# A change to a kernel

A Trainium2 kernel in raw Bass. Each change is traced through the code before it is run; then its result is given, and at the end why.

## The inputs

From the reference program:

~~~python
kernel_name = 'mk_recurrent_d1_jaxref_r8_f075e5'
~~~

The reference program's inputs, by name, type and shape:

~~~text
L0_attn_x: float32 [2, 1024, 128]
L0_attn_W_in: float32 [384, 128]
L0_attn_conv_w: float32 [192, 4]
L0_attn_conv_b: float32 [192]
L0_attn_W_gates: float32 [384, 192]
L0_attn_b_gates: float32 [384]
L0_attn_forget_base: float32 [192]
L0_attn_W_out: float32 [128, 192]
L0_ffn_Wqkv: float32 [6, 128, 3072]
L0_ffn_q_scale: float32 [6, 64]
L0_ffn_k_scale: float32 [6, 64]
L0_ffn_Wo: float32 [6, 1024, 128]
L0_ffn_ln_g: float32 [6, 128]
L0_ffn_ln_b: float32 [6, 128]
L0_ffn_W1: float32 [6, 128, 682]
L0_ffn_b1: float32 [6, 682]
L0_ffn_W2: float32 [6, 341, 128]
L0_ffn_b2: float32 [6, 128]
~~~

## The kernel

This version passes the check below. Parts that the changes do not touch are left out, as marked.

~~~python
import math
from contextlib import ExitStack
import numpy as np
import concourse.bass as bass
# ... lines 5 to 10 stand in the diff
P = 128
B, SEQ, DIM = 2, 1024, 128
TILES = SEQ // P
HIDDEN, CONV_K = 192, 4
HID_LO, HID_HI = P, HIDDEN - P
DEPTH, HEADS, DH, WINDOW = 6, 16, 64, 32
INNER = HEADS * DH
HP = HEADS // 2
# ... lines 19 to 21 left out
MASKED = -1e30
LN_EPS = 1e-5
NORM_FLOOR_SQ = 1e-24
STEPS = DEPTH * TILES
LOOP = 6
DRAIN = 5
COLS = 512
SM_G, SM_B, SM_B2, SM_VAL, SM_GATE = 0, 1, 2, 3, 6
SMALL = 9
def valid(step):
    return not isinstance(step, int) or 0 <= step < STEPS
def valid(step):
    return not isinstance(step, int) or 0 <= step < STEPS
# ... lines 35 to 66 left out
def fill(order, i, what):
# ... lines 68 to 70 left out
    full = order(LOOP)
# ... lines 72 to 75 left out
def build(nc, a):
    with ExitStack() as ctx:
        def sb(name, shape, dt=F32):
            return ctx.enter_context(nc.sbuf_tensor(name, shape, dt))
        def sem(name):
            return ctx.enter_context(nc.semaphore(name))
        x = sb("x", [P, B, 1 + SEQ])
        xmid = sb("xmid", [P, B, 1 + SEQ])
# ... lines 84 to 91 left out
def recurrent_branch(nc, a, x, branch, ident, eps_col, s_const, w):
    with ExitStack() as ctx:
        def sb(name, shape, dt=F32):
            return ctx.enter_context(nc.sbuf_tensor(name, shape, dt))
        def sem(name):
            return ctx.enter_context(nc.semaphore(name))
# ... lines 98 to 141 left out
        with nc.Block() as block:
            @block.sync
            def _(sp):
# ... lines 145 to 157 left out
                sp.dma_start(w.rot[:, :, :], a["rot"]).then_inc(w.consts, 16)
                sp.dma_start(w.scales[:, :, :].rearrange("p l d -> p (l d)"), a["scales"].partition_broadcast(P)).then_inc(w.consts, 16)
                sp.dma_start(w.mask[:, :, :], a["mask"]).then_inc(w.consts, 16)
                sp.dma_start(w.first[:, :, :], a["first"]).then_inc(w.consts, 16)
                w.load_first(sp)
            @block.gpsimd
            def _(pool):
                nc.gpsimd.memset(eps_col[:, :], LN_EPS).then_inc(s_set, 1)
                nc.gpsimd.memset(one_col[:, :], 1e-6).then_inc(s_set, 1)
                nc.gpsimd.memset(xh[:, :, 0:CONV_K - 1], 0.0).then_inc(s_set, 1)
                nc.gpsimd.memset(x[:, :, 0:1], 0.0).then_inc(s_set, 1)
# ... lines 169 to 174 stand in the diff
                for t in range(NT):
                    dve.wait_ge(s_x[t // PART], 16)
                    v.bn_stats(stats[:, t, :], xt[:, t, :]).then_inc(s_st, 1)
# ... lines 178 to 181 left out
                v.tensor_scalar(ve[:, :], mv[:, :, 1], LN_EPS, None, ALU.add).then_inc(s_ve, 1)
                dve.wait_ge(s_y0, 1)
                v.tensor_tensor(nw[:, :], rstd[:, :], rstd[:, :], ALU.mult).then_inc(s_nw, 1)
                dve.wait_ge(s_nw, 1)
                v.tensor_tensor(nw[:, :], nw[:, :], ve[:, :], ALU.mult).then_inc(s_nw, 1)
                dve.wait_ge(s_nw, 2)
                v.tensor_scalar(nw[:, :], nw[:, :], -0.5, 1.5, ALU.mult, ALU.add).then_inc(s_nw, 1)
                dve.wait_ge(s_nw, 3)
                v.tensor_tensor(rstd[:, :], rstd[:, :], nw[:, :], ALU.mult).then_inc(s_nw, 1)
                dve.wait_ge(s_nw, 4)
                for t in range(NT):
                    v.tensor_scalar(xt[:, t, :], xt[:, t, :], mv[:, t, 0:1], rstd[:, t:t + 1],
                                    ALU.subtract, ALU.mult).then_inc(s_xn, 1)
# ... lines 195 to 255 left out
            def _(act):
# ... lines 257 to 291 left out
            def _(pe):
                mm = nc.tensor.matmul
# ... lines 294 to 308 left out
                def from_y(c0, b):
                    hi = slice(HID_HI * b, HID_HI * (b + 1))
                    for half in range(2):
                        cols = slice(half * COLS, (half + 1) * COLS)
# ... lines 313 to 329 left out
                for b in range(B):
                    pe.wait_ge(s_i, 3)
                    pe.wait_ge(s_h, 4 + 2 * b)
                    hi = slice(HID_HI * b, HID_HI * (b + 1))
                    for half in range(2):
                        cols = slice(half * COLS, (half + 1) * COLS)
                        mm(ps[:, 2 * b + half, :], wo_lo[:, :], gate[:, b, cols], start=True, stop=False)
                        m = mm(ps[:, 2 * b + half, :], wo_hi[hi, :], gate[hi, 2, cols], start=False, stop=True)
# ... lines 338 to 340 left out
def layer_tiles(nc, ctx, a, xmid):
    def sb(name, shape, dt=F32):
        return ctx.enter_context(nc.sbuf_tensor(name, shape, dt))
    def sem(name):
        return ctx.enter_context(nc.semaphore(name))
# ... lines 346 to 352 stand in the diff
    w.ln_gb = sb("ln_gb", [P, SM_B2])
    w.b2 = sb("b2", [P, 2])
# ... lines 355 to 362 stand in the diff
    w.v_own = per_stream("v_own", [P, INNER])
    w.v_back = per_stream("v_back", [P, INNER])
    w.qbd = sb("qbd", [P, HP, 4, 2, WINDOW])
# ... lines 366 to 377 stand in the diff
        sp.dma_start(w.ln_gb[:, :], a["small"][l, :, 0:SM_B2]).then_inc(w.gb_in, 16)
    def load_w1(sp, l):
        sp.dma_start(w.w1[:, :], a["W1"][l, :, :]).then_inc(w.w1_in, 16)
    def load_b1(sp, l):
        sp.dma_start(w.b1[:, :], a["small"][l, :, SM_VAL:SMALL]).then_inc(w.w1_in, 16)
    def load_w2(sp, l):
        sp.dma_start(w.w2[:, 0:2, :], a["W2"][l, 0:2 * P, :].rearrange("(c p) n -> p c n", p=P)).then_inc(w.w2_in, 16)
        sp.dma_start(w.w2[0:FF - 2 * P, 2, :], a["W2"][l, 2 * P:FF, :]).then_inc(w.w2_in, 16)
# ... lines 386 to 399 stand in the diff
            g.memset(w.v_own[b][:, :], 0.0)
            g.memset(w.v_back[b][:, :], 0.0)
        g.memset(w.qbd[:, :, :, :, :], 0.0)
        g.memset(w.pbd[:, :, :, :, :, :], 0.0)
        g.memset(xmid[:, :, 0:1], 0.0)
        g.memset(w.ones[:, :], 1.0)
# ... lines 406 to 412 stand in the diff
        def sb(name, shape, dt=F32):
            return ctx.enter_context(nc.sbuf_tensor(name, shape, dt))
        def sem(name):
# ... lines 416 to 425 stand in the diff
        t2 = sb("t2", [P, 2 * INNER])
        qkr = per_stream("qkr", [P, 2 * INNER])
        v_new = per_stream("v_new", [P, INNER])
        pr = per_stream("pr", [P, HP, 2, 2 * WINDOW])
        rmax, rsum, rrec = (per_stream(n, [P, 2 * HP]) for n in ("rmax", "rsum", "rrec"))
        oT = sb("oT", [P, HP, 2, 2 * WINDOW])
        fx, fc, fsq, fxn, diag = (sb(n, [P, B, P]) for n in ("fx", "fc", "fsq", "fxn", "diag"))
        hid = sb("hid", [P, len(FF_CHUNKS), B, P])
        ps_qn = [ctx.enter_context(nc.psum_tensor(f"ps_qn{i}", [P, COLS], F32)) for i in range(2)]
        ps_tr = [ctx.enter_context(nc.psum_tensor(f"ps_tr{i}", [P, COLS], F32)) for i in range(2)]
        ps_s = ctx.enter_context(nc.psum_tensor("ps_s", [P, HP, 2, 2 * WINDOW], F32))
# ... lines 437 to 451 stand in the diff
        s_full, s_read = sem("scores_filled"), sem("scores_read")
        max_ready, shifted, exp_ready, sum_ready, rec_ready, probs_ready = map(streams, (
            "max_ready", "shifted", "exp_ready", "sum_ready", "rec_ready", "probs_ready"))
        fx_ready, diag_ready, fxn_ready, gel_ready = map(sem, (
            "fx_ready", "diag_ready", "fxn_ready", "gelu_ready"))
        NEWTON = 11
        def layer_of(step):
            return step // TILES
        def cols(step, lead):
# ... lines 461 to 466 stand in the diff
        def wait_fill(eng, sems, order, i, what):
            if exists(order, i, what):
                bank, n = fill(order, i, what)
                eng.wait_ge(sems[bank], n)
        def ring_free(eng, done, bank, count):
# ... lines 472 to 486 stand in the diff
                def move_v(i, b):
                    j = i - 1
                    if not valid(j):
                        return
                    if isinstance(j, int) and j == 0:
                        sp.wait_ge(cleared, 1)
                    else:
                        wait_fill(sp, pv_full, pv_order, i, ("pv", b, 1))
                    sp.dma_start(v_back[b][0:WINDOW, :], v_own[b][P - WINDOW:P, :]).then_inc(v_carried[b], 16)
                    wait_fill(sp, qn_done, qn_order, j, ("qkv", b, 5))
                    sp.dma_start(v_back[b][WINDOW:P, :], v_new[b][0:P - WINDOW, :]).then_inc(v_moved[b], 16)
                    sp.wait_ge(v_carried[b], (j + 1) * 16)
                    sp.dma_start(v_own[b][:, :], v_new[b][:, :]).then_inc(v_moved[b], 16)
                def load_next_wqkv(l):
                    i = l * TILES + TILES - 1
                    wait_fill(sp, qn_full, qn_order, i, ("qkv", 1, 1))
# ... lines 503 to 510 stand in the diff
                    again = 0 < l < DEPTH
                    for b in range(B):
# ... lines 513 to 525 left out
                    if again:
                        wait_fill(sp, qn_full, qn_order, i + 3, ("up", 2))
# ... lines 528 to 548 left out
                    else:
                        move_v(i + TILES - 1, 1)
            @block.tensor
            def _(pe):
                mm, tr = nc.tensor.matmul, nc.tensor.transpose
                def flat(t):
                    return t[:, :, :].rearrange("p b t -> p (b t)")
                def next_bank(i, what):
                    bank, n = fill(qn_order, i, what)
                    ring_free(pe, qn_done, bank, n)
                    return bank
                def qkv(i, b, chunks):
                    if not valid(i):
# ... lines 562 to 572 stand in the diff
                        return
                    pe.wait_ge(probs_ready[b], j + 1)
                    for f in range(2):
                        bank, n = fill(tr_order, i, ("probs", b, f))
                        ring_free(pe, tr_done, bank, n)
                        for m in range(4):
                            last = tr(ps_tr[bank][:, m * P:(m + 1) * P],
                                      pr[b][:, 4 * f + m, :, :].rearrange("p u k -> p (u k)"), ident[:, :])
                        last.then_inc(tr_full[bank], 1)
                def transpose_qk(i, b, k):
# ... lines 583 to 586 left out
                    for f in (2 * k, 2 * k + 1):
                        bank, n = fill(tr_order, i, ("qk", b, f))
                        ring_free(pe, tr_done, bank, n)
                        for m in range(4):
                            last = tr(ps_tr[bank][:, m * P:(m + 1) * P], qkr[b][:, (4 * f + m) * P:(4 * f + m + 1) * P],
                                      ident[:, :])
                        last.then_inc(tr_full[bank], 1)
                def scores(i, b):
# ... lines 595 to 599 left out
                    if b:
                        pe.wait_ge(s_read, 2 * j + 1)
                    else:
                        wait_prev(pe, s_read, 2 * j, j)
                    for hp in range(HP):
                        for u in range(2):
                            for odd in range(2):
                                w = 2 * u + odd
                                last = mm(ps_s[64 * odd:64 * odd + 64, hp, u, :],
# ... lines 609 to 611 left out
                def probs_v(i, b):
# ... lines 613 to 617 left out
                    for f in range(2):
# ... lines 619 to 621 left out
                        for m in range(8):
                            hp, odd = 4 * f + m // 2, m % 2
                            v = (v_own if odd else v_back)[b]
                            for h in range(2):
                                head = 2 * hp + h
                                last = mm(ps_pv[bank][DH * h:DH * (h + 1), m * DH:(m + 1) * DH], v[:, head * DH:(head + 1) * DH],
                                          pbd[:, hp, odd, h, :, :].rearrange("p u q -> p (u q)"), start=True, stop=True)
                        last.then_inc(pv_full[bank], 1)
                def out_projection(i, b):
# ... lines 631 to 635 left out
                    if valid(j):
# ... lines 637 to 639 left out
                        for hp in range(HP):
                            last = mm(ps_pv[bank][:, 0:P], wo[:, hp, :], oT[:, hp, :, :].rearrange("p a c -> p (a c)"),
                                      start=(hp == 0), stop=(hp == HP - 1))
                    if b == 0 and valid(m):
                        pe.wait_ge(w2_in, (layer_of(m) + 1) * 32)
                        wait_fill(pe, qn_done, qn_order, i - 1, ("up", 2))
                        for c, (r, w) in enumerate(FF_CHUNKS):
                            last = mm(ps_pv[bank][:, DOWN], w2[0:w, c, :], hid[0:w, c, :, :].rearrange("p b t -> p (b t)"),
                                      start=(c == 0), stop=(c == len(FF_CHUNKS) - 1))
                    if b == 0 and valid(n):
                        wait_fill(pe, qn_done, qn_order, i, "centre")
                        for s in range(B):
                            last = mm(ps_pv[bank][:, VAR + s:VAR + s + 1], fsq[:, s, :], mean_col[:, :], start=True, stop=True)
                    if b == 0 or not valid(n):
                        last.then_inc(pv_full[bank], 1)
                def ffn_broadcast(i):
# ... lines 656 to 660 left out
                    mm(ps_pv[bank][:, DOWN], ones[:, :], flat(diag), start=True, stop=True).then_inc(pv_full[bank], 1)
                def ffn_centre(i):
# ... lines 663 to 665 left out
                    pe.wait_ge(fx_ready, n + 1)
                    bank = next_bank(i, "centre")
                    mm(ps_qn[bank][:, 0:B * P], centre_w[:, :], flat(fx), start=True, stop=True).then_inc(qn_full[bank], 1)
                def ffn_up(i, c):
# ... lines 670 to 672 left out
                    if c == 0:
                        pe.wait_ge(w1_in, (layer_of(m) + 1) * 32)
                        pe.wait_ge(fxn_ready, m + 1)
                    r, w = FF_CHUNKS[c]
                    bank = next_bank(i, ("up", c))
# ... lines 678 to 684 stand in the diff
                    if b == 0:
                        ffn_centre(i)
                    qkv(i, b, (2, 3))
                    out_projection(i, b)
                    transpose_qk(i, b, 0)
                    if b == 0:
                        qkv(i, b, (4,))
                    else:
                        ffn_up(i, 0)
                    transpose_qk(i, b, 1)
                    if b == 0:
                        qkv(i, b, (5,))
                    else:
                        ffn_up(i, 1)
                    scores(i, b)
                    if b == 1:
                        qkv(i, b, (4, 5))
                        ffn_up(i, 2)
                        ffn_broadcast(i)
                pe.wait_ge(cleared, 1)
                pe.wait_ge(centre_ready, 1)
                steps(pe, half)
            @block.scalar
            def _(act):
# ... lines 709 to 711 left out
                def evac_probs(i, b):
# ... lines 713 to 717 left out
                    for k in range(2):
                        bank, n = fill(tr_order, i, ("probs", b, k))
                        act.wait_ge(tr_full[bank], n)
                        for u in range(2):
                            rows = slice(DH * u, DH * (u + 1))
                            last = f(pbd[rows, 4 * k:4 * k + 4, :, :, u, :].rearrange("p m a h q -> p (m a h) q"),
# ... lines 724 to 753 left out
                def evac_qk(i, b):
# ... lines 755 to 761 left out
                    for k in range(2):
                        bank, n = fill(tr_order, i, ("qk", b, k))
                        act.wait_ge(tr_full[bank], n)
                        for h in range(2):
                            rows = slice(DH * h, DH * (h + 1))
                            last = f(qbd[rows, 4 * k:4 * k + 4, :, h, :],
                                     ps_tr[bank][rows, :].rearrange("p (m w q) -> p m w q", m=4, w=4), ACT.Copy)
                        last.then_inc(tr_done[bank], 1)
                    act.wait_ge(k_carried[b], j + 1)
                    for k in range(2):
                        bank, n = fill(tr_order, i, ("qk", b, 2 + k))
                        act.wait_ge(tr_full[bank], n)
                        f(kT[b][:, 4 * k:4 * k + 4, WINDOW:],
                          ps_tr[bank][:, :].rearrange("p (m t) -> p m t", m=4), ACT.Copy).then_inc(tr_done[bank], 1)
# ... lines 776 to 780 left out
                def ffn_square(i):
# ... lines 782 to 785 left out
                    act.wait_ge(qn_full[bank], k)
# ... lines 787 to 791 left out
                    f(fsq[:, :, :].rearrange("p b t -> p (b t)"), ps_qn[bank][:, 0:B * P], ACT.Square).then_inc(qn_done[bank], 1)
                def ffn_gelu(i, c):
# ... lines 794 to 797 left out
                    act.wait_ge(qn_full[bank], k)
                    if c == 0 and not (isinstance(m, int) and m == 0):
                        wait_fill(act, pv_full, pv_order, i, ("out", 0))
# ... lines 801 to 807 stand in the diff
                    if b == 0:
                        ffn_square(i)
                    evac_qkv(i, b, (2, 3))
                    if b == 0:
# ... lines 812 to 824 stand in the diff
            def _(dve):
                v = nc.vector
                def shift_in(i, b):
                    if not valid(i):
# ... lines 829 to 836 stand in the diff
                    for c in (2, 3):
                        wait_fill(dve, qn_done, qn_order, s, ("qkv", b, c))
                    wait_prev(dve, newton[b], NEWTON * s, s)
                    v.tensor_reduce(ss[b][:, 0:2 * HEADS], sq[b][:, :].rearrange("p (h d) -> p h d", d=DH),
                                    AX.X, ALU.add).then_inc(ss_sum[b], 1)
                def floor(s, b):
                    if not valid(s):
                        return
                    dve.wait_ge(ss_sum[b], s + 1)
                    v.tensor_scalar(ss[b][:, 0:2 * HEADS], ss[b][:, 0:2 * HEADS], NORM_FLOOR_SQ, None,
                                    ALU.max).then_inc(ss_ready[b], 1)
                def sine(s, b, k):
# ... lines 849 to 855 left out
                    for c in (2 * k, 2 * k + 1):
                        wait_fill(dve, qn_done, qn_order, s, ("qkv", b, c))
                    part = slice(k * INNER, (k + 1) * INNER)
                    swapped = qk[b][:, part].rearrange("p (h s d) -> p h s d", s=2, d=DH // 2)[:, :, ::-1, :]
                    v.tensor_tensor(t2[:, part].rearrange("p (h s d) -> p h s d", s=2, d=DH // 2), swapped,
                                    tab[:, 2 * k + 1:2 * k + 2, :].rearrange("p o (s d) -> p o s d", s=2)
                                    .broadcast_to([P, HEADS, 2, DH // 2]), ALU.mult).then_inc(rotated[b], 1)
                def cosine(s, b, k):
# ... lines 864 to 867 left out
                    v.tensor_tensor(src, src, tab[:, 2 * k:2 * k + 1, :].broadcast_to([P, HEADS, DH]),
                                    ALU.mult).then_inc(rotated[b], 1)
                def inverse_root(s, b, n, k):
                    lo = 0 if valid(s) else 2 * HEADS
                    hi = 2 * HEADS + B if b == 0 and valid(n) else 2 * HEADS
# ... lines 873 to 875 left out
                    if k > 0:
                        dve.wait_ge(newton[b], NEWTON * s + k)
                    if k == 0:
                        if valid(s):
                            dve.wait_ge(ss_ready[b], s + 1)
# ... lines 881 to 885 left out
                    elif k == 1:
                        ins = v.tensor_scalar(y.bitcast(I32), y.bitcast(I32), -1.0, float(0x5f3759df), ALU.mult, ALU.add)
                    elif k % 3 == 2:
                        ins = v.tensor_tensor(t, y, y, ALU.mult)
                    elif k % 3 == 0:
                        ins = v.scalar_tensor_tensor(t, t, -0.5, w, ALU.mult, ALU.mult)
                    else:
                        ins = v.scalar_tensor_tensor(y, t, 1.5, y, ALU.add, ALU.mult)
                    ins.then_inc(newton[b], 1)
                def carry_k(i, b):
                    j = i - 1
                    if not valid(j):
# ... lines 898 to 904 stand in the diff
                    dve.wait_ge(s_full, 2 * j + b + 1)
# ... lines 906 to 912 stand in the diff
                    dve.wait_ge(s_read, 2 * j + b + 1)
                    v.tensor_reduce(rmax[b][:, :], pr[b][:, :, :, :].rearrange("p m u k -> p (m u) k"), AX.X,
                                    ALU.max).then_inc(max_ready[b], 1)
                def row_sums(j, b):
# ... lines 917 to 919 left out
                    v.tensor_reduce(rsum[b][:, :], pr[b][:, :, :, :].rearrange("p m u k -> p (m u) k"), AX.X,
                                    ALU.add).then_inc(sum_ready[b], 1)
# ... lines 922 to 931 left out
                def take_out0(i):
# ... lines 933 to 937 left out
                    if valid(n):
                        if not (isinstance(n, int) and n == 0):
                            dve.wait_ge(newton[0], NEWTON * i)
                        last = v.tensor_scalar(ss[0][:, 2 * HEADS:], ps_pv[bank][:, VAR:VAR + B], LN_EPS, None, ALU.add)
                    if valid(j):
                        last = residual(bank, j, 0)
                    if valid(m):
                        dve.wait_ge(b2_in, (layer_of(m) + 1) * 16)
                        last = v.scalar_tensor_tensor(x[:, :, cols(m, 1)],
                                                      ps_pv[bank][:, DOWN].rearrange("p (b t) -> p b t", b=B),
                                                      b2[:, 0:1], xmid[:, :, cols(m, 1)], ALU.add, ALU.add)
                    last.then_inc(pv_done[bank], 1)
                def take_out1(i):
# ... lines 951 to 955 left out
                    if valid(j):
                        last = residual(bank, j, 1)
                    if valid(m):
                        wait_fill(dve, qn_full, qn_order, i - 1, ("up", 2))
                        last = v.tensor_tensor(fxn[:, :, :].rearrange("p b t -> p (b t)"),
                                               fc[:, :, :].rearrange("p b t -> p (b t)"), ps_pv[bank][:, DOWN], ALU.mult)
                    last.then_inc(pv_done[bank], 1)
                    if valid(m):
                        dve.wait_ge(pv_done[bank], k)
                        dve.wait_ge(gb_in, (layer_of(m) + 1) * 16)
                        v.tensor_scalar(fxn[:, :, :], fxn[:, :, :], ln_gb[:, SM_G:SM_G + 1], ln_gb[:, SM_B:SM_B + 1],
                                        ALU.mult, ALU.add).then_inc(fxn_ready, 1)
                def ffn_shift(i):
                    n = i - 3
                    if not valid(n):
                        return
                    for b in range(B):
                        wait_fill(dve, pv_done, pv_order, i - 1, ("out", b))
                    if not (isinstance(n, int) and n == 0):
                        wait_fill(dve, qn_full, qn_order, i - 1, "centre")
                    v.tensor_copy(fx[0:64, :, :], xmid[0:64, :, cols(n, 1)])
                    v.tensor_copy(fx[64:P, :, :], xmid[64:P, :, cols(n, 0)]).then_inc(fx_ready, 1)
                def ffn_diag(i):
                    n = i - 3
                    if not valid(n):
                        return
                    dve.wait_ge(newton[0], NEWTON * (i + 1))
                    if not (isinstance(n, int) and n == 0):
                        wait_fill(dve, pv_full, pv_order, i - 1, ("out", 1))
                    for s in range(B):
                        last = v.tensor_scalar(diag[:, s, :], ident[:, :], rinv[0][:, 2 * HEADS + s:2 * HEADS + s + 1], None,
                                               ALU.mult)
                    last.then_inc(diag_ready, 1)
                def ffn_gate(i, c):
# ... lines 990 to 992 left out
                    w = FF_CHUNKS[c][1]
                    bank, k = fill(qn_order, i, ("up", c))
                    dve.wait_ge(gel_ready, 3 * m + c + 1)
# ... lines 996 to 1002 stand in the diff
                    s, j = i - 1, i - 2
                    take_out1(i)
                    carry_k(i, 0)
                    masked(j, 1)
                    ffn_shift(i)
                    maxima(j, 1)
                    sine(s, 1, 0)
                    square_sums(s, 1)
                    cosine(s, 1, 0)
                    floor(s, 1)
                    sine(s, 1, 1)
                    root(0)
                    row_sums(j, 1)
                    root(1)
# ... lines 1017 to 1025 stand in the diff
                    s, j = i, i - 1
                    take_out0(i)
                    carry_k(i, 1)
                    masked(j, 0)
                    maxima(j, 0)
                    sine(s, 0, 0)
                    square_sums(s, 0)
                    cosine(s, 0, 0)
                    floor(s, 0)
                    sine(s, 0, 1)
                    root(0)
                    row_sums(j, 0)
                    root(1)
# ... lines 1039 to 1059 stand in the diff
            def _(pool):
                g = nc.gpsimd
                def tables(i):
# ... lines 1063 to 1065 left out
                    g.tensor_tensor(tab[:, :, :].rearrange("p k d -> p (k d)").unsqueeze(1),
                                    rot[:, at(i), :], scales[:, bass.ds(layer_of(i), 1), :],
                                    ALU.mult).then_inc(tab_ready, 1)
                def add(s, b, k):
# ... lines 1070 to 1074 left out
                    part = slice(k * INNER, (k + 1) * INNER)
                    g.tensor_tensor(qkr[b][:, part], qk[b][:, part], t2[:, part], ALU.add).then_inc(added[b], 1)
                def scale(s, b, k):
                    if not valid(s):
                        return
                    if k == 0:
                        pool.wait_ge(newton[b], NEWTON * (s + 1))
                    pool.wait_ge(added[b], 2 * s + k + 1)
                    part = qkr[b][:, k * INNER:(k + 1) * INNER].rearrange("p (h d) -> p h d", d=DH)
                    g.tensor_tensor(part, part, rinv[b][:, k * HEADS:(k + 1) * HEADS].unsqueeze(2)
                                    .broadcast_to([P, HEADS, DH]), ALU.mult).then_inc(qk_ready[b], 1)
                def less_max(j, b):
# ... lines 1087 to 1089 left out
                    rows = pr[b][:, :, :, :].rearrange("p m u k -> p (m u) k")
                    g.tensor_tensor(rows, rows, rmax[b][:, :].unsqueeze(2).broadcast_to([P, 2 * HP, 2 * WINDOW]),
                                    ALU.subtract).then_inc(shifted[b], 1)
                def scale_probs(j, b):
                    if not valid(j):
                        return
                    pool.wait_ge(rec_ready[b], j + 1)
# ... lines 1097 to 1103 stand in the diff
                    less_max(j, other)
                    add(s, other, 0)
                    scale_probs(j, other)
                    add(s, other, 1)
                    scale(s, other, 0)
                    scale(s, other, 1)
                pool.wait_ge(consts, 64)
                steps(pool, half)
def combine(nc, a, x, branch, ident):
    with ExitStack() as ctx:
        def sem(name):
            return ctx.enter_context(nc.semaphore(name))
# ... lines 1116 to 1120 left out
        xin_in, sig_ready, silu_ready, prod_ready, tr_full, sum_ready, out_sent = map(sem, (
            "c_input", "c_sigmoid", "c_silu", "c_product", "c_transposed", "c_sum", "c_out"))
        QUARTERS = 4
        def quarter(t, q, lead=0):
            return t[:, q // 2, lead + (q % 2) * COLS:lead + (q % 2 + 1) * COLS]
        with nc.Block() as block:
            @block.sync
            def _(sp):
# ... lines 1129 to 1137 left out
            def _(act):
# ... lines 1139 to 1141 left out
            def _(dve):
                v = nc.vector
                def add_input(q):
                    dve.wait_ge(xin_in, 16 * QUARTERS)
                    dve.wait_ge(tr_full, q + 1)
                    v.tensor_tensor(out[:, 4 * q:4 * q + 4, :].rearrange("p t d -> p (t d)"), ps[:, q, :],
                                    xin[:, 4 * q:4 * q + 4, :].rearrange("p t d -> p (t d)"), ALU.add).then_inc(sum_ready, 1)
                for q in range(QUARTERS):
                    dve.wait_ge(sig_ready, q + 1)
                    v.tensor_tensor(quarter(sig, q), quarter(sig, q), quarter(x, q, 1), ALU.mult).then_inc(silu_ready, 1)
                    dve.wait_ge(silu_ready, q + 1)
                    v.tensor_tensor(quarter(sig, q), quarter(sig, q), quarter(branch, q), ALU.mult).then_inc(prod_ready, 1)
# ... lines 1154 to 1157 left out
            def _(pe):
# ... lines 1159 to 1165 left out
def rotary_constants():
    f = np.float32
    half = np.arange(0, DH, 2, dtype=f)
    inv_freq = (f(1.0) / np.power(f(10000.0), half / f(DH))).astype(f)
    t = np.arange(SEQ, dtype=f)
    freqs = (t[:, None] * inv_freq[None, :]).astype(f)
    base = ((half + f(0.4 * DH)) / f(1.4 * DH)).astype(f)
    power = ((t - f(SEQ // 2)) / f(WINDOW // 2)).astype(f)
    scale = np.power(base[None, :], power[:, None]).astype(f)
    cos, sin, inv = np.cos(freqs), np.sin(freqs), (f(1.0) / scale)
    parts = []
    for s in (scale, inv):
        c, n = cos * s, sin * s
        parts += [c, c, -n, n]
# ... lines 1180 to 1195 stand in the diff
    import concourse.bacc as bacc
    from concourse.bass_utils import run_bass_kernel_spmd
    def arr(v):
        return np.ascontiguousarray(v)
    by_channel = np.stack([*np.asarray(L0_attn_conv_w).T, np.asarray(L0_attn_conv_b),
                           *np.asarray(L0_attn_b_gates).reshape(2, HIDDEN), np.asarray(L0_attn_forget_base)], 1)
    rec_par = np.stack([by_channel[0:HID_LO], np.concatenate([by_channel[HID_LO:], by_channel[HID_LO:]])], 1)
    qs, ks = np.asarray(L0_ffn_q_scale), np.asarray(L0_ffn_k_scale)
    swap = np.r_[DH // 2:DH, 0:DH // 2]
    scales = np.concatenate([qs, qs[:, swap], ks, ks[:, swap]], 1).reshape(-1)
    small = np.zeros((DEPTH, P, SMALL), np.float32)
    small[:, :, SM_G], small[:, :, SM_B], small[:, :, SM_B2] = np.asarray(L0_ffn_ln_g), np.asarray(L0_ffn_ln_b), np.asarray(L0_ffn_b2)
    b1 = np.asarray(L0_ffn_b1)
# ... lines 1209 to 1215 stand in the diff
        "w_out_t": arr(np.asarray(L0_attn_W_out).T), "rec_par": arr(rec_par), "Wqkv": arr(L0_ffn_Wqkv), "Wo": arr(L0_ffn_Wo),
        "W1": arr(L0_ffn_W1), "W2": arr(L0_ffn_W2), "scales": arr(scales), "small": small,
        "rot": rotary_constants(), "mask": mask_constants(), "first": first, "ident": np.eye(P, dtype=np.float32),
# ... lines 1219 to 1225 left out
~~~

## The check

Each version is built for the chip and then run in the instruction-level simulator with its race detector on. The run must end, and the outputs must be finite and agree with the reference within bounds. A version can fail by a data race, a semaphore race, a deadlock, NaN or inf, wrong values, a read of memory that it has not written, or a refusal by the build. The simulator fills memory that was never written with NaN and refuses most reads of bytes that still belong to an earlier tile.

## Change 1, to the kernel above

~~~diff
--- before.py
+++ after.py
@@ -5,6 +5,7 @@
 from concourse import mybir
 F32 = mybir.dt.float32
 I32 = mybir.dt.int32
+F32R = mybir.dt.float32r
 ALU = mybir.AluOpType
 ACT = mybir.ActivationFunctionType
 AX = mybir.AxisListType
@@ -169,6 +170,9 @@
                 w.clear(nc.gpsimd)
                 pool.wait_ge(s_const, 16)
                 nc.gpsimd.tensor_scalar(w.centre_w[:, :], ident[:, :], -1.0 / DIM, None, ALU.add).then_inc(w.centre_ready, 1)
+                for part in range(3):
+                    w.split_high(nc.gpsimd.tensor_copy, pool, 0, part)
+                    w.split_low(nc.gpsimd, pool, 0, part)
             @block.vector
             def _(dve):
                 v = nc.vector
@@ -346,7 +350,8 @@
     def per_stream(name, shape):
         return [sb(f"{name}{b}", shape) for b in range(B)]
     w = LayerTiles()
-    w.wqkv = sb("wqkv", [P, 3 * INNER])
+    w.w_raw = sb("w_raw", [P, INNER])
+    w.w_hi, w.w_lo = sb("w_hi", [P, 3 * INNER], F32R), sb("w_lo", [P, 3 * INNER], F32R)
     w.wo = sb("wo", [P, HP, DIM])
     w.w1 = sb("w1", [P, 2 * FF])
     w.w2 = sb("w2", [P, len(FF_CHUNKS), DIM])
@@ -355,8 +360,8 @@
     w.b1 = sb("b1", [P, SMALL - SM_VAL])
     w.rot = sb("rot", [P, TILES, 4 * DH])
     w.scales = sb("scales", [P, DEPTH, 4 * DH])
-    w.mask = sb("mask", [P, TILES, P])
-    w.first = sb("first", [P, TILES, WINDOW])
+    w.mask = sb("mask", [P, 2, P])
+    w.first = sb("first", [P, 2, WINDOW])
     w.centre_w = sb("centre_w", [P, P])
     w.mean_col = sb("mean_col", [P, 1])
     w.ones = sb("ones", [P, P])
@@ -366,12 +371,20 @@
     w.kT = per_stream("kT", [P, HP, WINDOW + P])
     w.pbd = sb("pbd", [P, HP, 2, 2, 2, WINDOW])
     w.consts, w.cleared, w.centre_ready = sem("consts_loaded"), sem("cleared"), sem("centre_w_ready")
-    w.wqkv_in = [sem(f"w{n}_loaded") for n in "qkv"]
+    w.wqkv_in, w.hi_ready, w.lo_ready = [[sem(f"w{n}_{what}") for n in "qkv"] for what in ("loaded", "high", "low")]
     w.wo_in, w.gb_in, w.w1_in, w.w2_in, w.b2_in = map(sem, (
         "wo_loaded", "ln_gb_loaded", "w1_loaded", "w2_loaded", "b2_loaded"))
     def load_wqkv(sp, l, part):
         c = slice(part * INNER, (part + 1) * INNER)
-        sp.dma_start(w.wqkv[:, c], a["Wqkv"][l, :, c]).then_inc(w.wqkv_in[part], 16)
+        sp.dma_start(w.w_raw[:, :], a["Wqkv"][l, :, c]).then_inc(w.wqkv_in[part], 16)
+    def split_high(copy, eng, l, part):
+        c = slice(part * INNER, (part + 1) * INNER)
+        eng.wait_ge(w.wqkv_in[part], (l + 1) * 16)
+        copy(w.w_hi[:, c], w.w_raw[:, :]).then_inc(w.hi_ready[part], 1)
+    def split_low(e, eng, l, part):
+        c = slice(part * INNER, (part + 1) * INNER)
+        eng.wait_ge(w.hi_ready[part], l + 1)
+        e.tensor_tensor(w.w_lo[:, c], w.w_raw[:, :], w.w_hi[:, c].bitcast(F32), ALU.subtract).then_inc(w.lo_ready[part], 1)
     def load_wo(sp, l):
         sp.dma_start(w.wo[:, :, :], a["Wo"][l, :, :].rearrange("(c p) n -> p c n", p=P)).then_inc(w.wo_in, 16)
     def load_gb(sp, l):
@@ -386,14 +399,16 @@
     def load_b2(sp, l):
         sp.dma_start(w.b2[:, :], a["small"][l, :, SM_B2:SM_B2 + 2]).then_inc(w.b2_in, 16)
     def load_first(sp):
-        for part in range(3):
-            load_wqkv(sp, 0, part)
+        load_wqkv(sp, 0, 0)
         load_wo(sp, 0)
         load_gb(sp, 0)
         load_w1(sp, 0)
         load_b1(sp, 0)
         load_w2(sp, 0)
         load_b2(sp, 0)
+        for part in (1, 2):
+            sp.wait_ge(w.lo_ready[part - 1], 1)
+            load_wqkv(sp, 0, part)
     def clear(g):
         for b in range(B):
             g.memset(w.kT[b][:, :, :], 0.0)
@@ -406,7 +421,7 @@
         g.memset(w.mean_col[:, :], 1.0 / DIM).then_inc(w.cleared, 1)
     w.load_wqkv, w.load_wo, w.load_gb, w.load_w1, w.load_b1, w.load_w2, w.load_b2 = (
         load_wqkv, load_wo, load_gb, load_w1, load_b1, load_w2, load_b2)
-    w.load_first, w.clear = load_first, clear
+    w.load_first, w.clear, w.split_high, w.split_low = load_first, clear, split_high, split_low
     return w
 def layers(nc, a, x, xmid, ident, w):
     with ExitStack() as ctx:
@@ -416,10 +431,10 @@
             return ctx.enter_context(nc.semaphore(name))
         def per_stream(name, shape):
             return [sb(f"{name}{b}", shape) for b in range(B)]
-        wqkv, wo, w1, w2, ln_gb, b2, b1, rot, scales, mask, first, centre_w, mean_col, ones, v_own, v_back, qbd, kT, pbd = (
-            w.wqkv, w.wo, w.w1, w.w2, w.ln_gb, w.b2, w.b1, w.rot, w.scales, w.mask, w.first, w.centre_w, w.mean_col, w.ones, w.v_own, w.v_back, w.qbd, w.kT, w.pbd)
+        w_hi, w_lo, wo, w1, w2, ln_gb, b2, b1, rot, scales, mask, first, centre_w, mean_col, ones, v_own, v_back, qbd, kT, pbd = (
+            w.w_hi, w.w_lo, w.wo, w.w1, w.w2, w.ln_gb, w.b2, w.b1, w.rot, w.scales, w.mask, w.first, w.centre_w, w.mean_col, w.ones, w.v_own, w.v_back, w.qbd, w.kT, w.pbd)
         tab = sb("tab", [P, 4, DH])
-        xs = per_stream("xs", [P, P])
+        xs_hi, xs_lo = ([sb(f"xs_{n}{b}", [P, P], F32R) for b in range(B)] for n in ("hi", "lo"))
         qk = per_stream("qk", [P, 2 * INNER])
         sq = per_stream("sq", [P, 2 * INNER])
         ss, rinv, newt = (per_stream(n, [P, 2 * HEADS + B]) for n in ("ss", "rinv", "newt"))
@@ -437,15 +452,15 @@
         ps_pv = [ctx.enter_context(nc.psum_tensor(f"ps_pv{i}", [P, COLS], F32)) for i in range(2)]
         DOWN = slice(P, P + B * P)
         VAR = P + B * P
-        consts, cleared, centre_ready, wqkv_in, wo_in, gb_in, w1_in, w2_in, b2_in = (
-            w.consts, w.cleared, w.centre_ready, w.wqkv_in, w.wo_in, w.gb_in, w.w1_in, w.w2_in, w.b2_in)
+        consts, cleared, centre_ready, lo_ready, wo_in, gb_in, w1_in, w2_in, b2_in = (
+            w.consts, w.cleared, w.centre_ready, w.lo_ready, w.wo_in, w.gb_in, w.w1_in, w.w2_in, w.b2_in)
         qn_full, qn_done = [[sem(f"qn_{n}{i}") for i in range(2)] for n in ("filled", "evacuated")]
         tr_full, tr_done = [[sem(f"tr_{n}{i}") for i in range(2)] for n in ("filled", "evacuated")]
         pv_full, pv_done = [[sem(f"pv_{n}{i}") for i in range(2)] for n in ("filled", "evacuated")]
         def streams(name):
             return [sem(f"{name}{b}") for b in range(B)]
         tab_ready = sem("tab_ready")
-        xs_ready, ss_sum, ss_ready, newton = map(streams, ("xs_ready", "ss_sum", "ss_ready", "newton"))
+        xs_high, xs_ready, ss_sum, ss_ready, newton = map(streams, ("xs_high", "xs_ready", "ss_sum", "ss_ready", "newton"))
         rotated, added, qk_ready = map(streams, ("rotated", "added", "qk_ready"))
         v_carried, v_moved = map(streams, ("v_carried", "v_moved"))
         k_carried = streams("k_carried")
@@ -461,6 +476,8 @@
             return bass.ds((step % TILES) * P + lead, P)
         def at(step):
             return bass.ds(step % TILES, 1)
+        def later(step):
+            return bass.ds((step % TILES + TILES - 1) // TILES, 1)
         def wait_prev(eng, semaphore, value, step):
             if not (isinstance(step, int) and step == 0):
                 eng.wait_ge(semaphore, value)
@@ -472,15 +489,25 @@
             if not (isinstance(count, int) and count == 1):
                 eng.wait_ge(done[bank], count - 1)
         def steps(eng, half):
-            for i in range(LOOP):
-                half(i, 0)
-                half(i, 1)
-            with eng.Fori(LOOP, STEPS) as i:
-                half(i, 0)
-                half(i, 1)
+            def change(i):
+                half(i, 0, None)
+                half(i, 1, layer_of(i + 1))
+                half(i + 1, 0, layer_of(i + 1))
+                half(i + 1, 1, None)
+            def plain(i):
+                half(i, 0, None)
+                half(i, 1, None)
+            for i in range(TILES - 1):
+                plain(i)
+            change(TILES - 1)
+            with eng.Fori(TILES + 1, STEPS - TILES, TILES) as i0:
+                with eng.Fori(i0, i0 + TILES - 2) as i:
+                    plain(i)
+                change(i0 + TILES - 2)
+            with eng.Fori(STEPS - TILES + 1, STEPS) as i:
+                plain(i)
             for i in range(STEPS, STEPS + DRAIN):
-                half(i, 0)
-                half(i, 1)
+                plain(i)
         with nc.Block() as block:
             @block.sync
             def _(sp):
@@ -503,8 +530,10 @@
                     w.load_wqkv(sp, l + 1, 0)
                     move_v(i, 1)
                     wait_fill(sp, qn_full, qn_order, i, ("qkv", 1, 3))
+                    sp.wait_ge(lo_ready[0], l + 2)
                     w.load_wqkv(sp, l + 1, 1)
                     wait_fill(sp, qn_full, qn_order, i, ("qkv", 1, 5))
+                    sp.wait_ge(lo_ready[1], l + 2)
                     w.load_wqkv(sp, l + 1, 2)
                 for l in range(DEPTH + 1):
                     i = l * TILES
@@ -562,11 +591,13 @@
                         return
                     if 0 in chunks:
                         pe.wait_ge(xs_ready[b], i + 1)
-                    pe.wait_ge(wqkv_in[chunks[0] // 2], (layer_of(i) + 1) * 16)
+                    pe.wait_ge(lo_ready[chunks[0] // 2], layer_of(i) + 1)
                     for c in chunks:
                         bank = next_bank(i, ("qkv", b, c))
-                        mm(ps_qn[bank][:, :], xs[b][:, :], wqkv[:, c * COLS:(c + 1) * COLS],
-                           start=True, stop=True).then_inc(qn_full[bank], 1)
+                        part = slice(c * COLS, (c + 1) * COLS)
+                        mm(ps_qn[bank][:, :], xs_hi[b][:, :], w_hi[:, part], start=True, stop=False)
+                        mm(ps_qn[bank][:, :], xs_hi[b][:, :], w_lo[:, part], start=False, stop=False)
+                        mm(ps_qn[bank][:, :], xs_lo[b][:, :], w_hi[:, part], start=False, stop=True).then_inc(qn_full[bank], 1)
                 def transpose_probs(i, b):
                     j = i - 2
                     if not valid(j):
@@ -678,7 +709,7 @@
                     mm(ps_qn[bank][0:w, 0:B * P], w1[:, r:r + w], flat(fxn), start=True, stop=True)
                     mm(ps_qn[bank][0:w, B * P:2 * B * P], w1[:, FF + r:FF + r + w], flat(fxn),
                        start=True, stop=True).then_inc(qn_full[bank], 1)
-                def half(i, b):
+                def half(i, b, change):
                     transpose_probs(i, b)
                     qkv(i, b, (0, 1))
                     probs_v(i, b)
@@ -801,7 +832,7 @@
                     w = FF_CHUNKS[c][1]
                     f(hid[0:w, c, :, :].rearrange("p b t -> p (b t)"), ps_qn[bank][0:w, B * P:2 * B * P], ACT.Gelu,
                       bias=b1[0:w, len(FF_CHUNKS) + c:len(FF_CHUNKS) + c + 1], scale=1.0).then_inc(gel_ready, 1)
-                def half(i, b):
+                def half(i, b, change):
                     evac_probs(i, b)
                     evac_qkv(i, b, (0, 1))
                     evac_pv(i, b)
@@ -812,13 +843,21 @@
                         exps(i - 2, 1)
                     else:
                         exps(i - 1, 0)
+                    if b == 1 and change is not None:
+                        w.split_high(round_weights, act, change, 0)
                     evac_qk(i, b)
+                    if b == 0 and change is not None:
+                        w.split_high(round_weights, act, change, 2)
                     if b == 1:
                         ffn_gelu(i, 0)
                         ffn_gelu(i, 1)
                     evac_qkv(i, b, (4, 5))
                     if b == 1:
                         ffn_gelu(i, 2)
+                    if b == 1 and change is not None:
+                        w.split_high(round_weights, act, change, 1)
+                def round_weights(out, weights):
+                    return f(out, weights, ACT.Copy)
                 act.wait_ge(cleared, 1)
                 steps(act, half)
             @block.vector
@@ -829,8 +868,16 @@
                         return
                     if not (isinstance(i, int) and i == 0):
                         wait_fill(dve, qn_full, qn_order, i - 1, ("qkv", b, 5))
-                    v.tensor_copy(xs[b][0:64, :], x[0:64, b, cols(i, 1)])
-                    v.tensor_copy(xs[b][64:P, :], x[64:P, b, cols(i, 0)]).then_inc(xs_ready[b], 1)
+                    v.tensor_copy(xs_hi[b][0:64, :], x[0:64, b, cols(i, 1)])
+                    v.tensor_copy(xs_hi[b][64:P, :], x[64:P, b, cols(i, 0)]).then_inc(xs_high[b], 1)
+                def shift_in_low(i, b):
+                    if not valid(i):
+                        return
+                    dve.wait_ge(xs_high[b], i + 1)
+                    for rows, lead in ((slice(0, 64), 1), (slice(64, P), 0)):
+                        last = v.tensor_tensor(xs_lo[b][rows, :], x[rows, b, cols(i, lead)], xs_hi[b][rows, :].bitcast(F32),
+                                               ALU.subtract)
+                    last.then_inc(xs_ready[b], 1)
                 def square_sums(s, b):
                     if not valid(s):
                         return
@@ -898,7 +945,7 @@
                         return
                     wait_prev(dve, s_full, 2 * j + b - 1, j)
                     v.tensor_tensor(kT[b][:, :, 0:WINDOW], kT[b][:, :, P:P + WINDOW],
-                                    first[:, at(j), :].broadcast_to([P, HP, WINDOW]), ALU.mult).then_inc(k_carried[b], 1)
+                                    first[:, later(j), :].broadcast_to([P, HP, WINDOW]), ALU.mult).then_inc(k_carried[b], 1)
                 def masked(j, b):
                     if not valid(j):
                         return
@@ -906,7 +953,7 @@
                     wait_fill(dve, tr_full, tr_order, j + 1, ("probs", b, 1))
                     flat = pr[b][:, :, :, :].rearrange("p m u k -> p m (u k)")
                     v.tensor_tensor(flat, ps_s[:, :, :, :].rearrange("p m u k -> p m (u k)"),
-                                    mask[:, at(j), :].broadcast_to([P, HP, P]), ALU.add).then_inc(s_read, 1)
+                                    mask[:, later(j), :].broadcast_to([P, HP, P]), ALU.add).then_inc(s_read, 1)
                 def maxima(j, b):
                     if not valid(j):
                         return
@@ -996,7 +1043,7 @@
                     gel = hid[0:w, c, :, :].rearrange("p b t -> p (b t)")
                     v.scalar_tensor_tensor(gel, ps_qn[bank][0:w, 0:B * P], b1[0:w, c:c + 1], gel,
                                            ALU.add, ALU.mult).then_inc(qn_done[bank], 1)
-                def half0(i):
+                def half0(i, change):
                     def root(*ks):
                         for k in ks:
                             inverse_root(i - 1, 1, None, k)
@@ -1017,9 +1064,13 @@
                     row_recips(j, 1)
                     root(2)
                     cosine(s, 1, 1)
+                    if change is not None:
+                        w.split_low(v, dve, change, 2)
                     shift_in(i, 1)
-                    root(*range(3, NEWTON))
-                def half1(i):
+                    root(3, 4)
+                    shift_in_low(i, 1)
+                    root(*range(5, NEWTON))
+                def half1(i, change):
                     def root(*ks):
                         for k in ks:
                             inverse_root(i, 0, i - 3, k)
@@ -1039,21 +1090,27 @@
                     row_recips(j, 0)
                     root(2)
                     cosine(s, 0, 1)
+                    if change is not None:
+                        w.split_low(v, dve, change, 0)
                     shift_in(i + 1, 0)
                     root(3)
                     ffn_gate(i, 0)
                     root(4)
                     ffn_gate(i, 1)
+                    shift_in_low(i + 1, 0)
                     root(*range(5, NEWTON))
                     ffn_diag(i)
                     ffn_gate(i, 2)
-                def half(i, b):
+                    if change is not None:
+                        w.split_low(v, dve, change, 1)
+                def half(i, b, change):
                     if b:
-                        half1(i)
+                        half1(i, change)
                     else:
-                        half0(i)
+                        half0(i, change)
                 dve.wait_ge(consts, 64)
                 shift_in(0, 0)
+                shift_in_low(0, 0)
                 steps(dve, half)
                 wait_fill(dve, pv_done, pv_order, STEPS + DRAIN - 1, ("out", 0))
             @block.gpsimd
@@ -1097,7 +1154,7 @@
                     rows = pr[b][:, :, :, :].rearrange("p m u k -> p (m u) k")
                     g.tensor_tensor(rows, rows, rrec[b][:, :].unsqueeze(2).broadcast_to([P, 2 * HP, 2 * WINDOW]),
                                     ALU.mult).then_inc(probs_ready[b], 1)
-                def half(i, b):
+                def half(i, b, change):
                     s, j, other = (i, i - 1, 0) if b else (i - 1, i - 2, 1)
                     if b:
                         tables(i)
@@ -1180,16 +1237,16 @@
     tab = np.concatenate(parts, 1).astype(f)
     return np.ascontiguousarray(tab.reshape(TILES, P, 4 * DH).transpose(1, 0, 2))
 def mask_constants():
-    m = np.full((2, 2, WINDOW, TILES, 2, 2 * WINDOW), MASKED, np.float32)
+    m = np.full((2, 2, WINDOW, 2, 2, 2 * WINDOW), MASKED, np.float32)
     q = np.arange(WINDOW)[:, None]
     k = np.arange(2 * WINDOW)[None, :]
     ok = (k >= q) & (k <= q + WINDOW)
     for par in range(2):
-        for t in range(TILES):
+        for t in range(2):
             for u in range(2):
                 valid = ok & ((k >= WINDOW) if t == 0 and u == 0 and par == 0 else True)
                 m[par, :, :, t, u, :] = np.where(valid, 0.0, MASKED)
-    return m.reshape(P, TILES, P)
+    return m.reshape(P, 2, P)
 def kernel(L0_attn_x, L0_attn_W_in, L0_attn_conv_w, L0_attn_conv_b, L0_attn_W_gates, L0_attn_b_gates,
            L0_attn_forget_base, L0_attn_W_out, L0_ffn_Wqkv, L0_ffn_q_scale, L0_ffn_k_scale, L0_ffn_Wo, L0_ffn_ln_g,
            L0_ffn_ln_b, L0_ffn_W1, L0_ffn_b1, L0_ffn_W2, L0_ffn_b2):
@@ -1209,7 +1266,7 @@
     for c, (r, m) in enumerate(FF_CHUNKS):
         small[:, 0:m, SM_VAL + c] = b1[:, r:r + m]
         small[:, 0:m, SM_GATE + c] = b1[:, FF + r:FF + r + m]
-    first = np.ones((P, TILES, WINDOW), np.float32)
+    first = np.ones((P, 2, WINDOW), np.float32)
     first[:, 0, :] = 0.0
     arrays = {
         "x": arr(L0_attn_x), "w_in_t": arr(np.asarray(L0_attn_W_in).T), "w_gates_t": arr(np.asarray(L0_attn_W_gates).T),
~~~

### Trace

1. Hunks in order.
- Alias `F32R`.
- GpSimd splits layer 0 weights after `centre_w`: `w_raw`, `w_hi`, `w_lo`.
- `wqkv` [P,3072] becomes `w_raw` [P,1024] plus two F32R [P,3072] buffers.
- `mask` and `first` shrink from 8 planes to 2, indexed by `later`.
- New semaphores `hi_ready[3]`, `lo_ready[3]`; `split_high`, `split_low`; `load_wqkv` targets `w_raw`.
- `load_first` serialises parts 1 and 2 behind `lo_ready`.
- `xs` becomes `xs_hi`/`xs_lo`, with `xs_high`.
- `steps` gets plain and change steps and nested loops.
- SP's next-layer loads gain `lo_ready` waits.
- PE `qkv` issues three matmuls per bank and waits `lo_ready`.
- ACT `half` gains three `split_high` calls; DVE gains `shift_in_low` and three `split_low` calls.
- Host mask and first arrays shrink.

2. Space. Growth is 4096 + 24576 - 12288 = 16384 bytes, plus 1024 for `xs`, minus 3072 for `mask` and 768 for `first`: net 13568. Visible residents during the layers: x and xmid 16400, branch 8192 (shape inferred from `quarter`), ident 512; layer tiles about 96.7 KB (with FF near 341); layer-block tiles 90288. The sum is about 212.1 thousand bytes. The Trainium skill's SBUF page leaves about 208 KiB, 212992 bytes. It fits by several hundred bytes, but FF and other allocations are in left-out lines, so a small refusal risk remains.

3. Operands. GpSimd, ACT and DVE write F32R into SBUF, and F32 bitcasts read it back; none of GpSimd's operands is in PSUM. Both matmul operands are F32R. The three matmuls use `start=True`, then False, False into one 512-column bank, one accumulation group, with the increment on the last. No other group is opened between them. This closes.

4. Layer 0. SP loads part 0, giving `wqkv_in[0]`=16. GpSimd waits 16, copies to `w_hi`, increments `hi_ready[0]` to 1, waits 1, subtracts, and increments `lo_ready[0]` to 1. SP then passes `sp.wait_ge(w.lo_ready[part - 1], 1)` and overwrites `w_raw` with part 1. Each reader is done before each overwrite, and part 2 follows alike. The remaining layer 0 loads are queued ahead of these waits, and GpSimd needs only part 0 to begin. No cycle.

5. Loop coverage. TILES=8, STEPS=48. Plain steps 0..6, then `change(7)` covers 7 and 8. The outer loop has i0=9,17,25,33; its inner loop covers 9..14, then `change(15)` covers 15 and 16; at i0=33, 33..38, then 39 and 40. The last loop covers 41..47, and the drain 48..52. No step is missed. `later` gives 0 for a tile 0 and (t+7)//8=1 for t=1..7, matching the two planes.

6. `xs` reuse. `shift_in` waits for `qn_full` of `("qkv", b, 5)` at i-1 before rewriting `xs_hi`; that increment sits on the third matmul, after the last reads of `xs_hi` and `xs_lo`. `shift_in_low` waits `xs_high[b]` at i+1, and PE waits `xs_ready`, incremented on the second subtraction. For step 0 both run before `steps`. Closed.

7. Reuse of `w_raw` and `w_hi` at the first layer change, step 7. SP waits for `qn_full` of `("qkv", 1, 1)`, then loads part 0 of layer 1. Were all layer 0 splits finished? PE had already waited `lo_ready[2]`>=1 at step 0, so yes. PE's last read of part 0 of `w_hi` is also behind that fill. Parts 1 and 2 are gated by fills `("qkv", 1, 3)` and `("qkv", 1, 5)`, plus `lo_ready[0]`>=2 and `lo_ready[1]`>=2. No race.

8. Does half (7,1) make progress? ACT calls `split_high(..., 1, 0)` before `evac_qk(7,1)`, after PE filled chunks 0 and 1; `wqkv_in[0]` reaches 32. DVE then runs `split_low` part 0, and `lo_ready[0]`=2 lets SP load part 1. ACT reaches part 1 after `ffn_gelu(i, 2)`; DVE reaches `split_low` part 1 after `ffn_gate(i, 2)`, which needs that gelu, issued earlier on ACT. PE's `ffn_broadcast` needs `diag`, written before that `split_low`. This closes: `lo_ready[1]`=2.

9. Does half (8,0) make progress? The call is `half(i + 1, 0, layer_of(i + 1))` with change=1. PE's printed order is `qkv(i, b, (2, 3))`, `out_projection`, `transpose_qk(i, b, 0)`, then for b=0 `qkv(i, b, (4,))`, and only then `transpose_qk(i, b, 1)`. For chunk 4, `chunks[0] // 2` is 2, so PE stops at `pe.wait_ge(lo_ready[2], 2)`, since layer_of(8)+1=2.

10. Who brings `lo_ready[2]` from 1 to 2? Only DVE's `w.split_low(v, dve, change, 2)` in `half0(8)`, which first waits `hi_ready[2]`>=2. That increment comes only from ACT's `w.split_high(round_weights, act, change, 2)` in half (8,0), placed directly after `evac_qk(i, b)`.

11. Can ACT finish `evac_qk(8,0)`? It drains `("qk", 0, 0)` and `("qk", 0, 1)`, filled by `transpose_qk(8, 0, 0)`. It then drains `("qk", b, 2 + k)`, that is f=2 and f=3, with `act.wait_ge(tr_full[bank], n)`. Those are filled by `for f in (2 * k, 2 * k + 1)` with k=1: `transpose_qk(8, 0, 1)`, which stands behind PE's blocked chunk 4 wait.

12. Could either engine go round? Each engine has one instruction stream, and a wait holds what follows in it; TensorE's pull-ahead of weight loads does not carry a later transpose past a semaphore wait. Could the fill number for f=2 be met by an earlier fill? f=0..3 are distinct fills per half in `tr_order`, and the PE has issued none for f=2 at step 8. The body of `fill` is left out, but a count satisfied early would break the passing evacuation. The cycle is PE chunk 4 → DVE low part 2 → ACT high part 2 → ACT `evac_qk` → PE second transpose → PE chunk 4.

13. Is it present earlier? Steps 0..7 run with `lo_ready[2]`>=1 already satisfied by GpSimd, so the first meeting is step 8. SP's loading of part 2 does not matter: even with `wqkv_in[2]`=32, ACT is not at the split.

14. Ranking. The cycle is fixed by program order and holds on every schedule. The space margin is the only possible earlier stop, and it adds up below the limit. No race or wrong value was found before step 8. The forecast is a hang at the first layer change, in half (8,0).

Verdict before the run: it deadlocks (chance of passing: 4 in 100).

### Result

The version deadlocked.

~~~text
DeadlockException: Deadlock detected!
simulate(): machine quiescent with 20 timeline(s) still parked — deadlock:
  core 0 I-10648: parked on SemWait { wait: SyncWait { sync_type: semaphore, id: 168, ant_name: Some("newton1"), wait_mode: sem_ge_imm, wait_value: Some(88), wait_reg: None }, receive_overhead_ns: 8 }
  core 0 I-3447: parked on SemWait { wait: SyncWait { sync_type: semaphore, id: 112, ant_name: Some("wv_low"), wait_mode: sem_ge_imm, wait_value: Some(2), wait_reg: None }, receive_overhead_ns: 12 }
  core 0 I-605: parked on SemWait { wait: SyncWait { sync_type: semaphore, id: 154, ant_name: Some("pv_filled0"), wait_mode: sem_ge_imm, wait_value: Some(21), wait_reg: None }, receive_overhead_ns: 0 }
  core 0 I-6505: parked on SemWait { wait: SyncWait { sync_type: semaphore, id: 150, ant_name: Some("tr_filled0"), wait_mode: sem_ge_imm, wait_value: Some(43), wait_reg: None }, receive_overhead_ns: 8 }
  core 0 I-8451: parked on SemWait { wait: SyncWait { sync_type: semaphore, id: 109, ant_name: Some("wv_high"), wait_mode: sem_ge_imm, wait_value: Some(2), wait_reg: None }, receive_overhead_ns: 7 }
[cut]
~~~

## Trying a fix

Steps 9 to 12 found this fault. `wv_low` at 2 is PE's chunk 4 wait; `wv_high` at 2 is DVE's part 2 wait; `tr_filled0` at 43 is likely ACT inside `evac_qk`. A repair must put ACT's part 2 split before that evacuation.

~~~diff
--- before.py
+++ after.py
@@ -846,7 +846,7 @@
                     if b == 1 and change is not None:
                         w.split_high(round_weights, act, change, 0)
-                    evac_qk(i, b)
                     if b == 0 and change is not None:
                         w.split_high(round_weights, act, change, 2)
+                    evac_qk(i, b)
                     if b == 1:
                         ffn_gelu(i, 0)
~~~

ACT now needs only `wqkv_in[2]` at 32 before the split. SP loads part 2 after chunk 5 of half (7,1) and `lo_ready[1]` at 2, both behind it. DVE needs `exps`, which still stands ahead, so PE gets `lo_ready[2]` and reaches the second transpose. No count or space changes. Later steps were never reached, so a fault in the nested loops or the values could still show; that risk is modest. Chance of passing: 87 in 100.

The patched version passed the check.

The run confirms that the cycle is gone and that later steps and the values pass in simulation; it was not run on a chip. The patch cures the fault: only the order on ACT changes. It gives up evacuating this half's transposes while part 2 is still arriving. "A repair must put" was too strong: swapping PE's chunk 4 with `transpose_qk(i, b, 1)` for stream 0 would break the same cycle; it was not run. "DVE needs `exps`" rests on left-out lines of `row_sums`.

## Why change 1 failed

The deciding rule is that an engine's wait holds its later instructions; it rests on the page "Trainium Architecture — The Big Picture" of the Trainium skill, which gives each engine its own instruction stream and program counter. Before the change PE waited on `wqkv_in`, raised by SP's load itself, with no work of ACT or DVE between that load and the wait. A chip would be harmed too, since no instruction outside the cycle makes these increments.

The trace in hindsight. Steps 9 to 11 decided it and hold. One step is false. Step 6: "For step 0 both run before `steps`" holds for stream 0 only; `shift_in(0, 1)` and `shift_in_low(0, 1)` run inside `half0(0)`, which harms nothing. Step 2's space sum rested on left-out allocations and a guessed FF; the build went through, so that doubt is settled. Step 12 rested on the left-out body of `fill`; the patched version's pass fits its reading. Step 8's half (7,1) did complete, since PE reached the chunk 4 wait of step 8.

To carry over. When a change puts a producer on another engine behind that engine's existing work, follow that work back: check that none of it waits, directly or through other engines, for something the consumer issues only after its new wait, in any iteration where the wait is not already met.
